# A change to a kernel

A Trainium2 kernel in raw Bass. Each change is traced through the code before it is run; then its result is given, and at the end why.

## The inputs

The reference program's inputs, by name, type and shape:

~~~text
x: float32 [3125, 256]
src: int32 [100000]
dst: int32 [100000]
node_type_24: int32 [3125]
L0_gnn_emb: float32 [24, 256]
L0_gnn_le_W1: float32 [1024, 512]
L0_gnn_le_b1: float32 [1024]
L0_gnn_ln_g: float32 [1024]
L0_gnn_ln_b: float32 [1024]
L0_gnn_le_W2: float32 [256, 1024]
L0_gnn_le_b2: float32 [256]
L0_gnn_W1: float32 [256, 256]
L0_gnn_al1: float32 [4, 64]
L0_gnn_ar1: float32 [4, 64]
L0_gnn_b1: float32 [256]
L0_gnn_W2: float32 [256, 256]
L0_gnn_al2: float32 [4, 64]
L0_gnn_ar2: float32 [4, 64]
L0_gnn_b2: float32 [256]
L0_ffn_gate_w: float32 [256, 8]
L0_ffn_gate_b: float32 [8]
L0_ffn_w1: float32 [8, 256, 1024]
L0_ffn_b1: float32 [8, 1024]
L0_ffn_w2: float32 [8, 1024, 256]
L0_ffn_b2: float32 [8, 256]
L1_gnn_W_w: float32 [256, 256]
L1_gnn_W_b: float32 [256]
L1_gnn_U_w: float32 [256, 256]
L1_gnn_U_b: float32 [256]
L1_gnn_V_w: float32 [256, 256]
L1_gnn_V_b: float32 [256]
L1_gnn_attn_l: float32 [256]
L1_gnn_attn_r: float32 [256]
L1_gnn_gamma: float32 [256]
L1_gnn_beta: float32 [256]
L1_ffn_W1: float32 [256, 1024]
L1_ffn_b1: float32 [1024]
L1_ffn_Wg: float32 [1024, 8]
L1_ffn_bg: float32 [8]
L1_ffn_Wd: float32 [8, 1024, 256]
L1_ffn_bd: float32 [8, 256]
~~~

## The kernel

This version passes the check below. Parts that the changes do not touch are left out, as marked.

~~~python
from contextlib import ExitStack
import numpy as np
import concourse.bass as bass
from concourse import mybir
F32 = mybir.dt.float32
BF16 = mybir.dt.bfloat16
I32 = mybir.dt.int32
U32 = mybir.dt.uint32
ALU = mybir.AluOpType
ACT = mybir.ActivationFunctionType
AX = mybir.AxisListType
ds = bass.ds
P = 128
N = 3125
D = 256
NB = -(-N // P)
NP = NB * P
TAIL = N - (NB - 1) * P
E = 100000
EC = -(-E // P)
ET = 4
EG = ET * P
NG = (E + NB * (EG - 1)) // EG
UN = 4
NG = -(-NG // UN) * UN
GC = -(-NG // P)
H = 4
# ... lines 28 to 36 left out
NT = (N + NE * (P - 1)) // P
TW = D + H
# ... lines 39 to 47 left out
DC = 512
MT = P // H
NQ = -(-HW // MT)
NDC = -(-N // DC)
# ... lines 52 to 58 stand in the diff
RING = 12
QP = 32
ST = 3 * QP
NR = -(-NB * QC * H // P)
BIG = float(2.0 ** 100)
# ... lines 64 to 96 left out
    def sb(name, shape, dt=F32):
        return ctx.enter_context(nc.sbuf_tensor(stage + name, shape, dt))
# ... lines 99 to 106 left out
    def sem(name):
        sems.append(nc.alloc_semaphore(stage + name))
        return sems[-1]
    return sb, ps, sem
def ln_stats(nc, v, act_std, X, mv, st, rstd, s_st, s_var, s_std, eps):
    with v.Fori(0, NB) as b:
        nc.vector.bn_stats(st[:, ds(b * 6, 6)], X[:, ds(b * D, D)]).then_inc(s_st, 1)
    v.wait_ge(s_st, NB)
    ln_finish(nc, v, mv, st, rstd, s_st, s_var, s_std, eps, NB)
def ln_finish(nc, v, mv, st, rstd, s_st, s_var, s_std, eps, base=0):
# ... lines 117 to 120 left out
    nc.vector.tensor_scalar(rstd[:, :], var, float(eps), None, ALU.add).then_inc(s_var, 1)
# ... lines 122 to 127 left out
def stage_setup(nc, C, A):
    with ExitStack() as ctx:
        sb, ps, sem = alloc(nc, ctx, "setup_")
        srcs = sb("srcs", [P, EC], I32)
        dsts = sb("dsts", [P, EC], I32)
        pairs = sb("pairs", [P, EC, 2], I32)
        padpair = sb("padpair", [1, P * QC, 2], I32)
        dstf = sb("dstf", [P, EC])
        dstn = sb("dstn", [P, EC], I32)
        below = C.below
        junk = sb("junk", [P, 2, EC])
# ... lines 139 to 159 left out
        full = E // EC
        rest = E - full * EC
        with nc.Block() as block:
            @block.sync
            def _(sp):
                sp.wait_ge(s_z, 4)
                sp.dma_start(dsts[0:full, :], A["dst"][0:full * EC].rearrange("(p c) -> p c", c=EC)).then_inc(s_e, 16)
                sp.dma_start(dsts[full:full + 1, 0:rest], A["dst"][full * EC:E].rearrange("(p c) -> p c", p=1)).then_inc(s_e, 16)
                sp.dma_start(srcs[0:full, :], A["src"][0:full * EC].rearrange("(p c) -> p c", c=EC)).then_inc(s_e, 16)
                sp.dma_start(srcs[full:full + 1, 0:rest], A["src"][full * EC:E].rearrange("(p c) -> p c", p=1)).then_inc(s_e, 16)
                sp.dma_start(dstn[0:full, :], A["dst"][1:full * EC + 1].rearrange("(p c) -> p c", c=EC)).then_inc(s_next, 16)
                sp.dma_start(dstn[full:full + 1, 0:rest - 1], A["dst"][full * EC + 1:E].rearrange("(p c) -> p c", p=1)).then_inc(s_next, 16)
                sp.wait_ge(s_pr, 2)
                sp.dma_start(C.edges[0:P * EC, :].rearrange("(p c) t -> p (c t)", c=EC), pairs[:, :, :].rearrange("p c t -> p (c t)")).then_inc(s_pair, 16)
                sp.dma_start(C.edges[P * EC:C.edge_rows, :].rearrange("(a c) t -> a (c t)", a=1), padpair[0:1, 0:C.edge_rows - P * EC, :].rearrange("p c t -> p (c t)")).then_inc(s_pair, 16)
# ... lines 175 to 184 left out
            def _(act):
                act.wait_ge(s_pool, 3)
                act.dma_start(C.X[:, 0:(NB - 1) * D].rearrange("p (b d) -> p b d", d=D),
                              A["x"][0:(NB - 1) * P, :].rearrange("(b p) d -> p b d", p=P)).then_inc(s_x, 16)
                act.dma_start(C.X[0:TAIL, (NB - 1) * D:NB * D], A["x"][(NB - 1) * P:N, :]).then_inc(s_x, 16)
# ... lines 190 to 193 left out
            def _(gp):
                nc.gpsimd.memset(C.X[:, (NB - 1) * D:NB * D], 0.0).then_inc(s_pool, 1)
# ... lines 196 to 280 left out
        sb, ps, sem = alloc(nc, ctx, "sort_")
# ... lines 282 to 286 left out
        to = [sb(f"to{k}", [P, 1], I32) for k in range(2)]
# ... lines 288 to 361 left out
        sb, ps, sem = alloc(nc, ctx, "encode_")
# ... lines 363 to 565 left out
        sb, ps, sem = alloc(nc, ctx, "count_")
# ... lines 567 to 686 left out
def stage_scores(nc, C, layer):
    with ExitStack() as ctx:
        sb, ps, sem = alloc(nc, ctx, f"scores{layer}_")
# ... lines 690 to 697 left out
        with nc.Block() as block:
# ... lines 699 to 704 left out
            def _(v):
# ... lines 706 to 719 left out
                most = lim[:, 0:H].unsqueeze(1).broadcast_to([P, NB, H])
# ... lines 721 to 750 left out
def stage_attend_dense(nc, C, layer):
    with ExitStack() as ctx:
        sb, ps, sem = alloc(nc, ctx, f"dense{layer}_")
        B = [sb(f"B{k}", [P, DC // P, H, P]) for k in range(2)]
        W = [sb(f"W{k}", [P, H, DC]) for k in range(2)]
        part = sb("part", [P, NQ, DC])
# ... lines 757 to 764 left out
        with nc.Block() as block:
            @block.sync
            def _(sp):
                with when_near(C, sp, 1):
                    for c in range(NDC):
                        if c >= 2:
                            sp.wait_ge(s_used, c - 1)
                        rows = C.rise_d[c * (DC // P) * H:(c * (DC // P) + blocks(c)) * H, :]
# ... lines 773 to 798 left out
            def _(act):
                with when_near(C, act, 1):
# ... lines 801 to 807 left out
                    def keep(c):
                        for b in range(blocks(c)):
                            u = c * (DC // P) + b
                            rows = min(P, width(c) - b * P)
# ... lines 812 to 822 left out
            def _(pe):
                with when_near(C, pe, 1):
                    def turn(c, b):
                        u = c * (DC // P) + b
                        rows = min(P, width(c) - b * P)
# ... lines 828 to 852 left out
def stage_attend(nc, C, table, layer):
    with ExitStack() as ctx:
        sb, ps, sem = alloc(nc, ctx, f"attend{layer}_")
        ix = [sb(f"ix{k}", [P, ET, 2], I32) for k in range(UN)]
        G = [sb(f"G{k}", [P, ET, TW]) for k in range(UN)]
# ... lines 858 to 872 left out
        s_g = [sem(f"s_g{k}") for k in range(UN)]
        s_use = sem("s_use"); s_init = sem("s_init"); s_sel = sem("s_sel"); s_go = sem("s_go")
        s_dl = sem("s_dl"); s_oh = sem("s_oh"); s_T = sem("s_T"); s_cp = sem("s_cp"); s_bc = sem("s_bc")
# ... lines 876 to 880 left out
        with nc.Block() as block:
# ... lines 882 to 896 left out
            def _(gp):
                with when_near(C, gp, 0):
# ... lines 899 to 902 left out
                    with gp.Fori(0, NG // UN) as i:
                        for k in range(UN):
                            hold(gp, s_ix[k], i * 16 + 16, s_go)
                            for j in range(ET):
                                gp.indirect_dma_start(out=G[k][:, j, :], out_offset=None, in_=table[:, :],
                                                      in_offset=bass.IndirectOffsetOnAxis(ap=ix[k][:, j, 0:1], axis=0)).then_inc(s_g[k], 16)
# ... lines 909 to 1065 left out
def stage_between(nc, C, A):
    with ExitStack() as ctx:
        sb, ps, sem = alloc(nc, ctx, "between_")
# ... lines 1069 to 1074 left out
        s_t = sem("s_t"); s_tc = sem("s_tc"); s_f = sem("s_f"); s_row = sem("s_row")
# ... lines 1076 to 1137 left out
def stage_route(nc, C, A):
    with ExitStack() as ctx:
        sb, ps, sem = alloc(nc, ctx, "route_")
# ... lines 1141 to 1151 left out
        slf = sb("slf", [P, NB]); sloti = sb("sloti", [P, NB], I32); vali = sb("vali", [P, NB], I32); val = sb("val", [P, NB])
        p_t = ps("p_tr", [P, 512]); p_l = ps("p_l", [P, 512]); p_c = ps("p_c", [P, 2, 512])
        s_w = sem("s_w"); s_pl = sem("s_pl"); s_v = sem("s_v"); s_a = sem("s_a"); s_st = sem("s_st"); s_var = sem("s_var"); s_std = sem("s_std")
        s_xa = sem("s_xa"); s_t = sem("s_t"); s_tc = sem("s_tc"); s_l = sem("s_l"); s_lc = sem("s_lc"); s_one = sem("s_one"); s_cs = sem("s_cs")
        s_ex0 = sem("s_ex0"); s_ex1 = sem("s_ex1"); s_slot = sem("s_slot"); s_sc = sem("s_sc")
        with nc.Block() as block:
# ... lines 1158 to 1163 left out
            def _(gp):
# ... lines 1165 to 1170 left out
                for b in range(NB):
                    gp.indirect_dma_start(out=C.ffn_in[:, :], out_offset=bass.IndirectOffsetOnAxis(ap=sloti[:, b:b + 1], axis=0),
                                          in_=xa[b][:, :], in_offset=None, bounds_check=NE * CS - 1, oob_is_err=False).then_inc(s_sc, 16)
                gp.wait_ge(s_sc, 16 * NB)
            @block.vector
            def _(v):
# ... lines 1177 to 1183 left out
                with v.Fori(0, NB) as b:
                    a = C.acc[:, ds(b * H * HW, H * HW)].rearrange("p (h d) -> p h d", h=H)[:, :, 0:HD]
                    x = C.X[:, ds(b * D, D)]
                    v.wait_ge(s_a, b * 4)
                    nc.vector.tensor_tensor(t1[:, :].rearrange("p (h d) -> p h d", h=H), a, den[:, ds(b * H, H)].unsqueeze(2).broadcast_to([P, H, HD]), ALU.mult).then_inc(s_a, 1)
# ... lines 1189 to 1196 left out
                for b in range(NB):
                    nc.vector.tensor_scalar(xa[b][:, :], C.X[:, b * D:b * D + D], mv[:, 2 * b:2 * b + 1], rstd[:, b:b + 1], ALU.subtract, ALU.mult).then_inc(s_xa, 1)
                v.wait_ge(s_pl, 3)
                nc.vector.tensor_scalar(val[:, :], vali[:, :], float(N), None, ALU.is_lt).then_inc(s_v, 1)
                v.wait_ge(s_l, NB)
                nc.vector.tensor_tensor(lg[:, :, :], p_l[:, 0:NB * NE].rearrange("p (b e) -> p b e", e=NE),
                                        gb[:, :].unsqueeze(1).broadcast_to([P, NB, NE]), ALU.add).then_inc(s_lc, NB)
# ... lines 1204 to 1209 left out
                nc.vector.tensor_tensor(ex[:, :, :], lg[:, :, :], mx8[:, :, 0:1].broadcast_to([P, NB, NE]), ALU.subtract).then_inc(s_ex0, 1)
# ... lines 1211 to 1213 left out
                nc.vector.tensor_tensor(one[:, :, :], C.iota[:, 0:NE].unsqueeze(1).broadcast_to([P, NB, NE]),
                                        ixf[:, :].unsqueeze(2).broadcast_to([P, NB, NE]), ALU.is_equal).then_inc(s_v, 1)
                v.wait_ge(s_v, 6)
                nc.vector.tensor_tensor(one[:, :, :], one[:, :, :], val[:, :].unsqueeze(2).broadcast_to([P, NB, NE]), ALU.mult).then_inc(s_one, 1)
                v.wait_ge(s_ex1, 1)
                nc.vector.tensor_reduce(sm[:, :], ex[:, :, :], AX.X, ALU.add).then_inc(s_v, 1)
# ... lines 1220 to 1227 left out
                nc.vector.tensor_tensor(pos3[:, :, :], run[:, :, :].rearrange("p e b -> p b e"), tot[:, :, :], ALU.subtract).then_inc(s_v, 1)
# ... lines 1229 to 1233 left out
                nc.vector.tensor_reduce(pos[:, :], pos3[:, :, :], AX.X, ALU.add).then_inc(s_v, 1)
                nc.vector.tensor_scalar(base[:, :], ixf[:, :], float(CS), None, ALU.mult).then_inc(s_v, 1)
                v.wait_ge(s_v, 14 + NE)
                nc.vector.scalar_tensor_tensor(out=kept[:, :], in0=pos[:, :], scalar=float(CAP), in1=val[:, :], op0=ALU.is_lt, op1=ALU.mult).then_inc(s_v, 1)
                nc.vector.tensor_tensor(slf[:, :], base[:, :], pos[:, :], ALU.add).then_inc(s_v, 1)
                v.wait_ge(s_v, 16 + NE)
                nc.vector.tensor_scalar(drop[:, :], kept[:, :], float(-NE * CS), float(NE * CS), ALU.mult, ALU.add).then_inc(s_v, 1)
                nc.vector.tensor_tensor(C.gate[:, :], sm[:, :], kept[:, :], ALU.mult).then_inc(s_v, 1)
                v.wait_ge(s_v, 18 + NE)
                nc.vector.tensor_tensor(sloti[:, :], slf[:, :], drop[:, :], ALU.add).then_inc(s_slot, 1)
                nc.vector.tensor_scalar(pos[:, :], pos[:, :], float(CAP - 1), None, ALU.min).then_inc(s_v, 1)
# ... lines 1245 to 1247 left out
            def _(act):
                ln_sqrt(nc, act, rstd, s_var, s_std)
                for b in range(NB):
                    act.wait_ge(s_t, b + 1)
# ... lines 1252 to 1255 left out
            def _(pe):
                pe.wait_ge(s_w, 48)
                for b in range(NB):
# ... lines 1259 to 1263 left out
                    t.then_inc(s_t, 1)
# ... lines 1265 to 1274 left out
def stage_experts(nc, C, A):
    with ExitStack() as ctx:
        sb, ps, sem = alloc(nc, ctx, "experts_")
# ... lines 1278 to 1284 left out
        p_t = ps("p_te", [P, KC, CS]); p_h = ps("p_he", [P, 2, 512]); p_y = ps("p_ye", [P, 2, 512])
        s_b = sem("s_b"); s_in = [sem(f"s_in{k}") for k in range(2)]; s_t = sem("s_t"); s_tc = sem("s_tc")
        s_h = sem("s_h"); s_hc = sem("s_hc"); s_y = sem("s_y"); s_yc = sem("s_yc"); s_yd = [sem(f"s_yd{k}") for k in range(2)]
        dst = sb("edst", [P, EC], I32); dstf = sb("edstf", [P, EC]); junk = [sb(f"ejunk{k}", [P, EC]) for k in range(2)]
# ... lines 1289 to 1297 stand in the diff
        full = E // EC
        rest = E - full * EC
        def load_quarter(eng, q, s_ix):
            off = eng.value_load(edge0i[0:1, q:q + 1], min_val=0, max_val=E)
            eng.dma_start(C.ixq[:, q, :, :].rearrange("p c t -> p (c t)"),
                          C.edges[ds(off, P * QR), :].rearrange("(p c) t -> p (c t)", c=QR)).then_inc(s_ix, 16)
# ... lines 1304 to 1306 left out
        with nc.Block() as block:
            @block.sync
            def _(sp):
# ... lines 1310 to 1320 left out
                sp.dma_start(dst[0:full, :], A["dst"][0:full * EC].rearrange("(p c) -> p c", c=EC)).then_inc(s_dst, 16)
                sp.dma_start(dst[full:full + 1, 0:rest], A["dst"][full * EC:E].rearrange("(p c) -> p c", p=1)).then_inc(s_dst, 16)
                for e in range(2, NE):
                    body(e, e % 2)
                    if e == NE - 2:
                        sp.wait_ge(s_edge0, 1)
                        for q in range(0, QN // 4):
                            load_quarter(sp, q, s_ix)
                for q in range(QN // 4, QN // 2):
                    load_quarter(sp, q, s_ix)
                sp.wait_ge(s_ix, 16 * (QN // 2))
            @block.gpsimd
            def _(gp):
                nc.gpsimd.iota(basei[:, :], pattern=[[P // H, QN]], base=0, channel_multiplier=0).then_inc(s_base, 1)
                nc.gpsimd.iota(sloti[:, :], pattern=[[0, 1]], base=0, channel_multiplier=1).then_inc(s_base, 1)
                def body(e, k):
                    gp.wait_ge(s_yc, e * TS + TS)
# ... lines 1338 to 1347 stand in the diff
                    load_quarter(gp, q, s_ixg)
                body(NE - 2, 0)
                for q in range(QN * 3 // 4, QN):
                    load_quarter(gp, q, s_ixg)
                body(NE - 1, 1)
                gp.wait_ge(s_yd[0], 16 * NE // 2)
                gp.wait_ge(s_yd[1], 16 * NE // 2)
            @block.vector
            def _(v):
                nc.vector.memset(dst[:, :], -1).then_inc(s_fill, 1)
# ... lines 1358 to 1364 stand in the diff
                nc.vector.tensor_copy(dstf[:, :], dst[:, :]).then_inc(s_q, 1)
                v.wait_ge(s_q, 4)
                done = [0]
                def boundaries(n):
                    for b in range(done[0] + 1, min(QB, done[0] + n + 1)):
                        if b >= 3:
                            v.wait_ge(s_cnt, b - 2)
                        nc.vector.tensor_scalar(junk[b % 2][:, :], dstf[:, :], float(b * P // H), 0.0, ALU.is_ge, ALU.add,
                                                accum_out=below[:, b:b + 1]).then_inc(s_cnt, 1)
                        done[0] = b
                def starts():
                    v.wait_ge(s_tot, 1)
                    nc.vector.tensor_scalar(edge0[:, :], p_q[:, 0:QN + 1], -1.0, float(E), ALU.mult, ALU.add).then_inc(s_q, 1)
                    v.wait_ge(s_q, 5)
                    nc.vector.memset(edge0[:, 0:1], 0.0).then_inc(s_q, 1)
                    v.wait_ge(s_q, 6)
                    nc.vector.tensor_copy(edge0i[:, :], edge0[0:1, 0:QN]).then_inc(s_edge0, 1)
                    nc.vector.tensor_tensor(size[:, :], edge0[:, 1:QN + 1], edge0[:, 0:QN], ALU.subtract).then_inc(s_q, 1)
# ... lines 1383 to 1414 stand in the diff
                        v.wait_ge(s_yd[k], (e - k) * 8)
                    for t in range(TS):
                        v.wait_ge(s_y, e * TS + t + 1)
                        nc.vector.tensor_tensor(y[k][:, t, :], p_y[:, t % 2, 0:D], b2[:, ds(e * D, D)], ALU.add).then_inc(s_yc, 1)
                        boundaries(1)
                    if e == 4:
                        starts()
                experts(v, body)
# ... lines 1423 to 1432 stand in the diff
                def body(e, k):
                    act.wait_ge(s_t, e + 1)
                    nc.scalar.copy(xT[:, :, :], p_t[:, :, :]).then_inc(s_tc, 1)
# ... lines 1436 to 1440 left out
            def _(pe):
                def body(e, k):
# ... lines 1443 to 1449 left out
                    m.then_inc(s_t, 1)
# ... lines 1451 to 1464 left out
                    if e == 4:
                        pe.wait_ge(s_q, 2)
                        pe.wait_ge(s_cnt, QB - 1)
                        nc.tensor.matmul(p_q[:, 0:QN + 1], onesq[:, :], below[:, :], start=True, stop=True).then_inc(s_tot, 1)
                experts(pe, body)
def stage_gated_in(nc, C, A):
    with ExitStack() as ctx:
        sb, ps, sem = alloc(nc, ctx, "gated_in_")
# ... lines 1473 to 1485 left out
        s_one = sem("s_one"); s_xn = sem("s_xn"); s_t = sem("s_t"); s_tc = sem("s_tc"); s_a = sem("s_a"); s_row = sem("s_row"); s_x = sem("s_x")
        s_rowd = [sem(f"s_rowd{k}") for k in range(2)]
        dlb = sb("dlb", [P, NB * QC * H], BF16); dlT = sb("dlT", [P, NR, P], BF16); p_d = ps("p_dg", [P, NR, P], BF16)
        s_db = sem("s_db"); s_dT = sem("s_dT"); s_dc = sem("s_dc"); s_dw = sem("s_dw")
        with nc.Block() as block:
            @block.sync
            def _(sp):
# ... lines 1493 to 1497 left out
                rest = NB * QC * H - (NR - 1) * P
                sp.dma_start(C.dlr_d[0:(NR - 1) * P, :].rearrange("(n p) e -> p n e", p=P), dlT[:, 0:NR - 1, :]).then_inc(s_dw, 16)
                sp.dma_start(C.dlr_d[(NR - 1) * P:NB * QC * H, :], dlT[0:rest, NR - 1, :]).then_inc(s_dw, 16)
                def back(b, k):
                    sp.wait_ge(s_row, b * 4 + 4)
                    sp.dma_start(C.tab3[ds(b * P, P), :], row[k][:, :]).then_inc(s_rowd[k], 16)
# ... lines 1504 to 1518 left out
            def _(gp):
                def split(b, k):
# ... lines 1521 to 1523 left out
                    for s in range(3):
                        part = wp[k][:, s, :]
                        nc.gpsimd.tensor_copy(part, wf[k][:, :]).then_inc(s_sp, 1)
                        if s < 2:
                            hold(gp, s_sp, b * 5 + s * 2 + 1, s_spg)
                            nc.gpsimd.tensor_tensor(wf[k][:, :], wf[k][:, :], part, ALU.subtract).then_inc(s_sp, 1)
                            gp.wait_ge(s_sp, b * 5 + s * 2 + 2)
                def gather(b):
                    from_step(4, gp, s_ya, b, b - 3)
                    gp.indirect_dma_start(out=yb[b % 4][:, :], out_offset=None, in_=C.ffn_out[:, :],
                                          in_offset=bass.IndirectOffsetOnAxis(ap=C.back[:, b:b + 1], axis=0)).then_inc(s_yb[b % 4], 16)
                late = 6
                nc.gpsimd.memset(b3S[:, :], 0.0).then_inc(s_bs, 1)
                for b in range(NB + late):
                    if b == late - 2:
# ... lines 1539 to 1542 left out
                        nc.gpsimd.tensor_tensor(b3[:, :], b3[:, :], b3S[0:1, :], ALU.subtract).then_inc(s_bs, 1)
# ... lines 1544 to 1547 left out
                        nc.gpsimd.tensor_tensor(b3[:, :], b3[:, :], b3m[:, :], ALU.subtract).then_inc(s_bs, 1)
# ... lines 1549 to 1555 left out
            def _(v):
                nc.vector.memset(onesS[:, :], 1.0).then_inc(s_one, 1)
                def add_experts(b):
                    yk = yb[b % 4]
                    x = C.X[:, b * D:b * D + D]
# ... lines 1561 to 1579 left out
                def front(b, k):
# ... lines 1581 to 1584 left out
                    nc.vector.tensor_scalar(xn[k][:, :], C.X[:, ds(b * D, D)], mv[:, ds(b * 2, 1)], rstd[:, ds(b, 1)],
                                            ALU.subtract, ALU.mult).then_inc(s_xn, 1)
                def back(b, k):
                    x = C.X[:, ds(b * D, D)]
# ... lines 1589 to 1610 left out
            def _(act):
                nc.scalar.copy(dlb[:, :].rearrange("p (b i j) -> p b i j", i=QC, j=H), C.dlq[:, :, :].rearrange("p (b j) i -> p b i j", j=H)).then_inc(s_db, 1)
                act.wait_ge(s_dT, 1)
                nc.scalar.copy(dlT[:, 0:NR - 1, :], p_d[:, 0:NR - 1, :]).then_inc(s_dc, 1)
                rest = NB * QC * H - (NR - 1) * P
# ... lines 1616 to 1619 left out
                def back(b, k):
                    act.wait_ge(s_t, b + 1)
# ... lines 1622 to 1624 left out
            def _(pe):
                pe.wait_ge(s_db, 1)
                for n in range(NR):
                    w = min(P, NB * QC * H - n * P)
# ... lines 1629 to 1633 left out
                def back(b, k):
# ... lines 1635 to 1640 left out
                    t.then_inc(s_t, 1)
# ... lines 1642 to 1649 left out
def when_even(C, eng, want):
    return eng.If(eng.value_load(C.even[0:1, 0:1], min_val=0, max_val=1) == want)
def stage_strips(nc, C, A):
    with ExitStack() as ctx:
        sb, ps, sem = alloc(nc, ctx, "strips_")
        G = [sb(f"G{k}", [P, H, 2 * D]) for k in range(RING)]
# ... lines 1656 to 1658 left out
        tv = [sb(f"tv{k}", [P, H, D]) for k in range(2)]; wrs = [sb(f"wrs{k}", [ST, H, D], BF16) for k in range(3)]
        sv = [sb(f"sv{k}", [P, H, 2 * D]) for k in range(2)]
        total = sb("total", [P, 2 * D]); h = total[:, 0:D]; den = total[:, D:2 * D]; U = [sb(f"U{k}", [P, D]) for k in range(2)]
        gam = sb("gam", [P, D]); bet = sb("bet", [P, D]); w1 = sb("w1", [P, KC, F]); wgt = sb("wg", [P, FC, NE]); bg = sb("bg", [P, NE])
        b1S = sb("b1S", [ST, F], BF16); onesS = sb("onesS", [ST, P], BF16)
        st = sb("st", [P, 6]); mv = sb("mv", [P, 2]); rstd = sb("rstd", [P, 1]); st2 = sb("st2", [P, 6]); mv2 = sb("mv2", [P, 2]); rstd2 = sb("rstd2", [P, 1])
        xn = [sb(f"xn{k}", [P, D]) for k in range(2)]; xT = sb("xT", [P, KC * P]); HT = sb("HT", [P, F])
        b1 = HT[0:1, :]; b1m = total[0:1, :].bitcast(BF16)
# ... lines 1667 to 1684 stand in the diff
                    group(g)
                b, i = divmod(g, QC)
                for back in (3, 2, 1):
                    if 0 <= b - back < NB:
                        tail(b - back, i + (back - 1) * QC)
        with nc.Block() as block:
            @block.sync
            def _(sp):
                with when_even(C, sp, 1):
# ... lines 1694 to 1718 left out
                    for g in range(RR, (NB + 2) * QC):
                        if g < NG4:
                            load_row(g)
                        b, i = divmod(g - 5, QC)
                        if i == 0 and b + 2 < NB:
                            if b >= 1:
                                sp.wait_ge(s_b, b * QC)
# ... lines 1726 to 1729 left out
                        b, i = divmod(g - 7, QC)
# ... lines 1731 to 1733 left out
                    for k in range(2):
                        sp.wait_ge(s_xfd[k], 16 * ((NB + 1 - k) // 2))
            @block.gpsimd
            def _(gp):
# ... lines 1738 to 1749 stand in the diff
                    def masks(g):
                        b, i = divmod(g, QC)
                        v.wait_ge(s_row[g % RR], 16 * (g // RR + 1))
                        if g >= 2:
# ... lines 1754 to 1757 left out
                        nc.vector.tensor_tensor(oh[g % 4][:, :, :], C.iota[:, 0:QP].unsqueeze(1).broadcast_to([P, H, QP]),
                                                C.dlq[:, b * H:(b + 1) * H, i:i + 1].broadcast_to([P, H, QP]), ALU.is_equal).then_inc(s_oh, 1)
                    nc.vector.tensor_tensor(ipt[:, :], C.ident[0:ST, :], C.iota[0:ST, :], ALU.mult).then_inc(s_ip, 1)
                    v.wait_ge(s_ip, 1)
                    nc.vector.tensor_reduce(ip[:, :], ipt[:, :], AX.X, ALU.add).then_inc(s_ip, 1)
                    v.wait_ge(s_ip, 2)
                    for s in range(1, 3):
# ... lines 1765 to 1775 stand in the diff
                        if g + 2 < NG4:
                            masks(g + 2)
# ... lines 1778 to 1784 stand in the diff
                            v.wait_ge(s_tot, 2 * b + 2)
                            nc.vector.reciprocal(den, den).then_inc(s_d, 1)
                            v.wait_ge(s_d, 4 * b + 1)
                            nc.vector.tensor_tensor(h, h, den, ALU.mult).then_inc(s_d, 1)
# ... lines 1789 to 1797 left out
                        if i == 3:
# ... lines 1799 to 1802 left out
                            nc.vector.scalar_tensor_tensor(out=h, in0=h, scalar=mv[:, 0:1], in1=gam[:, :], op0=ALU.subtract, op1=ALU.mult).then_inc(s_q, 1)
# ... lines 1804 to 1815 left out
                        if i == QC + 3:
# ... lines 1817 to 1822 left out
                            nc.vector.tensor_scalar(xn[b % 2][:, :], x, mv2[:, 0:1], rstd2[:, 0:1], ALU.subtract, ALU.mult).then_inc(s_xn, 1)
                        if i == 2 * QC + 5:
# ... lines 1825 to 1834 left out
                    nc.vector.tensor_tensor(b1, b1, b1S[0:1, :], ALU.subtract).then_inc(s_bs, 1)
# ... lines 1836 to 1839 left out
                    nc.vector.tensor_tensor(b1, b1, b1m, ALU.subtract).then_inc(s_bs, 1)
# ... lines 1841 to 1845 left out
            def _(act):
                with when_even(C, act, 1):
                    def group(g):
                        act.wait_ge(s_t, g + 1)
                        if g >= 1:
                            act.wait_ge(s_use, g)
                        nc.scalar.activation(p_s[:, 0:wide(g), :], tv[g % 2][:, 0:wide(g), :], ACT.Sigmoid).then_inc(s_s2, 1)
                        if g >= 2:
                            act.wait_ge(s_sg, g - 1)
                        nc.scalar.activation(sv[g % 2][:, 0:wide(g), D:2 * D], tv[g % 2][:, 0:wide(g), :], ACT.Sigmoid).then_inc(s_s, 1)
                    def tail(b, i):
                        if i == 0:
                            act.wait_ge(s_sg, (b + 1) * QC)
# ... lines 1859 to 1865 left out
                        if i == QC + 2:
                            act.wait_ge(s_var2, b + 1)
                            nc.scalar.activation(rstd2[:, :], rstd2[:, :], ACT.Sqrt).then_inc(s_std2, 1)
                        if i == QC + 4:
# ... lines 1870 to 1873 left out
                        if i == 2 * QC + 2:
# ... lines 1875 to 1881 left out
            def _(pe):
                with when_even(C, pe, 1):
                    def expand(g):
                        b = g // QC
                        pe.wait_ge(s_oT, g + 1)
                        if g % QC == 0:
                            pe.wait_ge(s_wr[b % 3], 48 * (b // 3 + 1))
                        if g >= 1:
                            pe.wait_ge(s_t, g)
                        for j in range(H):
                            t = nc.tensor.matmul(p_b[:, j % wide(g), :], ohT[g % 2][:, j * P:j * P + P], wrs[b % 3][:, j, :],
                                                 start=(j < wide(g)), stop=(wide(g) == H or j == H - 1))
                        t.then_inc(s_b, 1)
                    def sums(g):
                        b, i = divmod(g, QC)
                        pe.wait_ge(s_use, g + 1)
# ... lines 1898 to 1901 left out
                        for j in range(H):
                            t = nc.tensor.matmul(p_sg[j * QP:(j + 1) * QP, :], oh[g % 4][:, j, :], sv[g % 2][:, j % wide(g), :],
                                                 start=(i == 0), stop=(i == QC - 1), tile_position=(0, j * QP))
# ... lines 1905 to 1909 left out
                    def tail(b, i):
                        if i == QC + 4:
# ... lines 1912 to 1915 left out
                        if i in (QC + 6, QC + 7):
                            a = i - QC - 6
# ... lines 1918 to 1936 left out
def stage_gated(nc, C):
    with ExitStack() as ctx:
        sb, ps, sem = alloc(nc, ctx, "gated_")
        C.acc3 = sb("acc3", [P, NB * 2 * D]); C.wr3 = sb("wr3", [P, NB * 3 * D], BF16)
        C.ix = sb("ixall", [P, NG * ET, 2], I32); C.dl = sb("dlall", [P, NG * ET])
        s_wr = sem("s_wr"); s_ix = sem("s_ix"); s_dl = sem("s_dl"); s_store = sem("s_store")
        G = [sb(f"G{k}", [P, ET, 2 * D]) for k in range(UN)]
# ... lines 1944 to 1946 left out
        tv = sb("tv", [P, ET, D])
        sv = [sb(f"sv{k}", [P, ET, 2 * D]) for k in range(2)]
        p_oT = [ps(f"p_oT{k}", [P, 1024], BF16) for k in range(2)]; p_b = [ps(f"p_b{k}", [P, ET, D]) for k in range(2)]
        p_sg = [ps(f"p_sg{k}", [P, 2 * D]) for k in range(2)]
        s_g = [sem(f"s_g{k}") for k in range(UN)]
# ... lines 1952 to 1965 left out
        with nc.Block() as block:
# ... lines 1967 to 1980 left out
            def _(gp):
                with when_even(C, gp, 0):
                    gp.wait_ge(s_ix, 16 * NG)
                    for g in range(NG):
                        if g >= UN:
                            gp.wait_ge(s_use, g - UN + 1)
                        for j in range(ET):
                            gp.indirect_dma_start(out=G[g % UN][:, j, :], out_offset=None, in_=C.tab3[:, :],
                                                  in_offset=bass.IndirectOffsetOnAxis(ap=C.ix[:, g * ET + j, 0:1], axis=0)).then_inc(s_g[g % UN], 16)
# ... lines 1990 to 2080 left out
        sb, ps, sem = alloc(nc, ctx, "dense_")
# ... lines 2082 to 2084 left out
        C.xf = sb("xf", [P, NB * D])
# ... lines 2086 to 2115 left out
        sb, ps, sem = alloc(nc, ctx, "gate_")
# ... lines 2117 to 2268 left out
def dense_route(nc, C, A, w1, b1, Wd, bd, pr, slot, expert, s_wd, s_we):
    with ExitStack() as ctx:
        sb, ps, sem = alloc(nc, ctx, "pick_")
# ... lines 2272 to 2276 left out
        past = sb("past", [P, NT, NE]); pastn = sb("pastn", [P, NT])
# ... lines 2278 to 2280 left out
        s_m = sem("s_m"); s_e0 = sem("s_e0"); s_e1 = sem("s_e1"); s_v = sem("s_v"); s_pl = sem("s_pl"); s_one = sem("s_one"); s_cs = sem("s_cs")
# ... lines 2282 to 2373 left out
def dense_tiles(nc, C, w1, b1, Wd, bd, ones1, expert, s_we):
    with ExitStack() as ctx:
        sb, ps, sem = alloc(nc, ctx, "tiles_")
# ... lines 2377 to 2380 left out
        s_x = [sem(f"s_x{k}") for k in range(4)]; s_t = sem("s_t"); s_tc = sem("s_tc"); s_h = sem("s_h"); s_hc = sem("s_hc")
        s_one = sem("s_one"); s_y = sem("s_y"); s_yc = sem("s_yc"); s_yd = [sem(f"s_yd{k}") for k in range(2)]
        matmuls, copy_x, gelu = hidden_loops(nc, w1, b1, xT, HT, p_t, p_h, s_t, s_tc, s_h, s_hc, s_y)
        with nc.Block() as block:
            @block.sync
            def _(sp):
                def load(t, k):
                    from_step(4, sp, s_t, t, t - 3)
# ... lines 2389 to 2410 left out
            def _(pe):
                pe.wait_ge(s_one, 1)
                pe.wait_ge(s_we, 16)
                def front(t, k):
# ... lines 2415 to 2418 left out
                    m.then_inc(s_t, 1)
# ... lines 2420 to 2432 left out
def dense_out(nc, C, pr, slot, out):
    with ExitStack() as ctx:
        sb, ps, sem = alloc(nc, ctx, "out_")
        y = [sb(f"y{b}", [P, D]) for b in range(4)]
        s_y = [sem(f"s_y{k}") for k in range(4)]; s_x = sem("s_x"); s_out = sem("s_out")
        part = 5
        with nc.Block() as block:
            @block.gpsimd
            def _(gp):
                for b in range(NB):
                    if b >= 4:
                        gp.wait_ge(s_x, b - 3)
                    gp.indirect_dma_start(out=y[b % 4][:, :], out_offset=None, in_=C.ys_d[:, :],
                                          in_offset=bass.IndirectOffsetOnAxis(ap=slot[:, b:b + 1], axis=0)).then_inc(s_y[b % 4], 16)
            @block.vector
            def _(v):
                for b in range(NB):
                    x = C.X[:, b * D:b * D + D]
# ... lines 2451 to 2453 left out
            def _(sp):
                stores = 0
                for lo in range(0, NB - 1, part):
                    hi = min(lo + part, NB - 1)
                    sp.wait_ge(s_x, hi)
                    sp.dma_start(out[lo * P:hi * P, :].rearrange("(b p) d -> p b d", p=P),
                                 C.X[:, lo * D:hi * D].rearrange("p (b d) -> p b d", d=D)).then_inc(s_out, 16)
                    stores += 1
                sp.wait_ge(s_x, NB)
                sp.dma_start(out[(NB - 1) * P:N, :], C.X[0:TAIL, (NB - 1) * D:NB * D]).then_inc(s_out, 16)
                sp.wait_ge(s_out, 16 * (stores + 1))
def build(nc, A, out):
    C = Consts()
    C.edge_rows = P * EC + P * QC
    def dram(name, shape, dt=F32):
        return nc.dram_tensor(name, shape, dt, kind="Internal").ap()
    C.edges = dram("edges_d", (C.edge_rows, 2), I32)
    C.gtab_d = dram("gtab_d", (2, GC * P), I32)
    C.tab1 = dram("tab1_d", (NP, TW))
    C.tab2 = dram("tab2_d", (NP, TW))
    C.tab3 = dram("tab3_d", (NP, 2 * D))
    C.rise_d = dram("rise_d", (NB * H, P))
    C.u_d = dram("u_d", (NP, D))
    C.wr_d = dram("wr_d", (3, NP, D), BF16)
    C.xf_d = dram("xf_d", (NP, D))
    C.dlr_d = dram("dlr_d", (NB * QC * H, P), BF16)
    C.agg_d = dram("agg_d", (NP, 2 * D))
    C.xs_d = dram("xs_d", (NT * P, D))
    C.ys_d = dram("ys_d", (NT * P, D))
    C.ffn_in = dram("ffn_in_d", (NE * CS, D))
    C.ffn_out = dram("ffn_out_d", (NE * CS, D))
    with ExitStack() as ctx:
        sb, ps, sem = alloc(nc, ctx)
        C.X = sb("X", [P, NB * D])
        C.ident = sb("ident", [P, P]); C.bigi = sb("bigi", [P, P], BF16); C.identb = sb("identb", [P, P], BF16); C.iota = sb("iota", [P, P]); C.lab = sb("lab", [P, NB])
        C.gofs = sb("gofs", [1, GC * P], I32); C.gblk = sb("gblk_r", [1, GC * P], I32)
        C.gblkb = sb("gblkb", [P, GC * P], I32); C.gbase = sb("gbase", [P, GC * P])
        C.gate = sb("gate", [P, NB]); C.back = sb("back", [P, NB], I32)
        C.unsorted = sb("unsorted", [P, 1], I32); C.even = sb("even", [P, 1], I32)
# ... lines 2493 to 2514 left out
                stage_attend(nc, C, C.tab2, 2)
            stage_route(nc, C, A)
        sb, ps, sem = alloc(nc, ctx)
# ... lines 2518 to 2524 stand in the diff
        stage_gated(nc, C)
        stage_gate(nc, C, A)
        stage_dense(nc, C, A, out)
def laid_out(inputs):
# ... lines 2529 to 2535 left out
    return {
# ... lines 2537 to 2543 left out
        "w3": np.concatenate([a["L1_gnn_W_w"], a["L1_gnn_U_w"], a["L1_gnn_V_w"]], axis=1),
# ... lines 2545 to 2563 left out
~~~

## The check

Each version is built for the chip and then run in the instruction-level simulator with its race detector on. The run must end, and the outputs must be finite and agree with the reference within bounds. A version can fail by a data race, a semaphore race, a deadlock, NaN or inf, wrong values, a read of memory that it has not written, or a refusal by the build. The simulator fills memory that was never written with NaN and refuses most reads of bytes that still belong to an earlier tile. The race detector takes semaphore waits and drains, with what follows from them, as order. Queue order serves between TensorE's matmuls and transposes, except in the row-tile case below; on another engine it does not order a compute instruction's write after an earlier compute instruction's read, whatever the distance. It also counts as data races, when nothing orders them, two engines on one PSUM bank and 32-partition quadrant, reads included; two matmuls from different row tiles of one tiling mode into one bank and quadrant; and two Pool instructions in which different Q7 cores both read or both write the same 16 partitions, the cores being counted from each operand's start partition. A wait on an engine's compute instruction covers its earlier compute instructions. Most reads of SBUF or PSUM bytes last written under another tensor's name are refused, padding included.

## Change 1, to the kernel above

~~~diff
--- before.py
+++ after.py
@@ -52,7 +52,8 @@
 SLOPE = 0.2
 QN = NB * H
 QR = 8
-QC = QR + 1
+QM = 2
+QC = QR + QM
 QB = -(-N // 32)
 NG4 = NB * QC
 RR = 4
@@ -1289,9 +1290,9 @@
         below = sb("ebelow", [P, QN + 1]); onesq = sb("eonesq", [P, P]); edge0 = sb("edge0", [P, QN + 1]); edge0i = sb("edge0i", [1, QN], I32)
         size = sb("esize", [P, QN]); most = sb("emost", [P, 1]); ok = sb("eok", [P, 1])
         basei = sb("ebasei", [P, QN], I32); base = sb("ebase", [P, QN])
-        sloti = sb("esloti", [P, 1], I32); slot = sb("eslot", [P, 1]); over = sb("eover", [P, QN]); ends = sb("eends", [P, QN]); upto = sb("eupto", [P, QN])
+        sloti = sb("esloti", [P, 1], I32); slot = sb("eslot", [P, QM]); over = sb("eover", [P, QN]); ends = sb("eends", [P, QN]); upto = sb("eupto", [P, QN])
         lead = sb("elead", [P, QN]); first = sb("efirst", [P, QN]); jump = sb("ejump", [P, QN]); past = sb("epast", [P, QN]); full4 = sb("efull4", [P, NB])
-        none = sb("enone", [P, NB]); where = sb("ewhere", [P, NB]); wherei = sb("ewherei", [P, NB], I32)
+        none = sb("enone", [P, NB]); where = sb("ewhere", [P, NB]); wherei = sb("ewherei", [P, QM, NB], I32)
         p_q = ps("p_q", [P, 512])
         s_dst = sem("s_dst"); s_fill = sem("s_fill"); s_base = sem("s_base"); s_q = sem("s_q"); s_cnt = sem("s_cnt"); s_tot = sem("s_tot")
         s_edge0 = sem("s_edge0"); s_ix = sem("s_ix"); s_ixg = sem("s_ixg"); s_dl = sem("s_dl"); s_m = sem("s_m"); s_where = sem("s_where"); s_mixed = sem("s_mixed")
@@ -1338,10 +1339,11 @@
                     gp.dma_start(C.ffn_out[ds(e * CS, CS), :].rearrange("(t p) d -> p t d", p=P), y[k][:, :, :]).then_inc(s_yd[k], 16)
                 for e in range(NE - 3):
                     body(e, e % 2)
-                gp.wait_ge(s_where, 1)
-                for b in range(NB):
-                    gp.indirect_dma_start(out=C.mixed[:, b, :], out_offset=None, in_=C.edges[:, :],
-                                          in_offset=bass.IndirectOffsetOnAxis(ap=wherei[:, b:b + 1], axis=0)).then_inc(s_mixed, 16)
+                gp.wait_ge(s_where, QM)
+                for m in range(QM):
+                    for b in range(NB):
+                        gp.indirect_dma_start(out=C.mixed[:, m, b, :], out_offset=None, in_=C.edges[:, :],
+                                              in_offset=bass.IndirectOffsetOnAxis(ap=wherei[:, m, b:b + 1], axis=0)).then_inc(s_mixed, 16)
                 body(NE - 3, (NE - 3) % 2)
                 gp.wait_ge(s_edge0, 1)
                 for q in range(QN // 2, QN * 3 // 4):
@@ -1358,7 +1360,8 @@
                 nc.vector.memset(onesq[:, :], 1.0).then_inc(s_q, 1)
                 nc.vector.memset(below[:, :], 0.0).then_inc(s_q, 1)
                 v.wait_ge(s_base, 2)
-                nc.vector.tensor_copy(slot[:, :], sloti[:, :]).then_inc(s_m, 1)
+                for m in range(QM):
+                    nc.vector.tensor_scalar(slot[:, m:m + 1], sloti[:, :], float(m * P), None, ALU.add).then_inc(s_m, 1)
                 nc.vector.tensor_copy(base[:, :], basei[:, :]).then_inc(s_q, 1)
                 v.wait_ge(s_b, 32)
                 v.wait_ge(s_dst, 32)
@@ -1383,32 +1386,35 @@
                     v.wait_ge(s_q, 7)
                     by = lambda t: t[:, :].rearrange("p (b j) -> p b j", j=H)
                     nc.vector.tensor_scalar(over[:, :], size[:, :], float(-P * QR), 0.0, ALU.add, ALU.max).then_inc(s_m, 1)
-                    v.wait_ge(s_m, 2)
+                    v.wait_ge(s_m, QM + 1)
                     nc.vector.tensor_tensor_scan(ends[:, :], over[:, :], over[:, :], 0.0, ALU.add, ALU.bypass).then_inc(s_m, 1)
-                    v.wait_ge(s_m, 3)
+                    v.wait_ge(s_m, QM + 2)
                     nc.vector.tensor_tensor(upto[:, :], ends[:, :], over[:, :], ALU.subtract).then_inc(s_m, 1)
-                    v.wait_ge(s_m, 4)
+                    v.wait_ge(s_m, QM + 3)
                     nc.vector.tensor_tensor(by(lead), by(upto), by(upto)[:, :, 0:1].broadcast_to([P, NB, H]), ALU.subtract).then_inc(s_m, 1)
                     nc.vector.tensor_tensor(full4[:, :], by(ends)[:, :, H - 1], by(upto)[:, :, 0], ALU.subtract).then_inc(s_m, 1)
-                    v.wait_ge(s_m, 6)
+                    v.wait_ge(s_m, QM + 5)
                     nc.vector.scalar_tensor_tensor(out=first[:, :], in0=edge0[:, 0:QN], scalar=float(P * QR), in1=lead[:, :], op0=ALU.add, op1=ALU.subtract).then_inc(s_m, 1)
-                    nc.vector.tensor_scalar(past[:, :], lead[:, :], slot[:, 0:1], None, ALU.is_le).then_inc(s_m, 1)
-                    nc.vector.tensor_scalar(none[:, :], full4[:, :], slot[:, 0:1], float(P * EC), ALU.is_le, ALU.mult).then_inc(s_m, 1)
-                    v.wait_ge(s_m, 9)
+                    v.wait_ge(s_m, QM + 6)
                     nc.vector.tensor_copy(by(jump)[:, :, 0], by(first)[:, :, 0]).then_inc(s_m, 1)
                     nc.vector.tensor_tensor(by(jump)[:, :, 1:H], by(first)[:, :, 1:H], by(first)[:, :, 0:H - 1], ALU.subtract).then_inc(s_m, 1)
-                    v.wait_ge(s_m, 11)
-                    nc.vector.tensor_tensor(jump[:, :], jump[:, :], past[:, :], ALU.mult).then_inc(s_m, 1)
-                    v.wait_ge(s_m, 12)
-                    nc.vector.tensor_reduce(where[:, :], by(jump), AX.X, ALU.add).then_inc(s_m, 1)
-                    v.wait_ge(s_m, 13)
-                    nc.vector.tensor_scalar(where[:, :], where[:, :], slot[:, 0:1], float(P * EC), ALU.add, ALU.min).then_inc(s_m, 1)
-                    v.wait_ge(s_m, 14)
-                    nc.vector.tensor_tensor(wherei[:, :], where[:, :], none[:, :], ALU.max).then_inc(s_where, 1)
+                    for m in range(QM):
+                        base_m = QM + 8 + m * 5
+                        nc.vector.tensor_scalar(past[:, :], lead[:, :], slot[:, m:m + 1], None, ALU.is_le).then_inc(s_m, 1)
+                        nc.vector.tensor_scalar(none[:, :], full4[:, :], slot[:, m:m + 1], float(P * EC), ALU.is_le, ALU.mult).then_inc(s_m, 1)
+                        v.wait_ge(s_m, base_m + 2)
+                        nc.vector.tensor_tensor(past[:, :], jump[:, :], past[:, :], ALU.mult).then_inc(s_m, 1)
+                        v.wait_ge(s_m, base_m + 3)
+                        nc.vector.tensor_reduce(where[:, :], by(past), AX.X, ALU.add).then_inc(s_m, 1)
+                        v.wait_ge(s_m, base_m + 4)
+                        nc.vector.tensor_scalar(where[:, :], where[:, :], slot[:, m:m + 1], float(P * EC), ALU.add, ALU.min).then_inc(s_m, 1)
+                        v.wait_ge(s_m, base_m + 5)
+                        nc.vector.tensor_tensor(wherei[:, m, :], where[:, :], none[:, :], ALU.max).then_inc(s_where, 1)
+                        v.wait_ge(s_where, m + 1)
                     nc.vector.tensor_reduce(most[:, :], full4[:, :], AX.X, ALU.max).then_inc(s_q, 1)
                     nc.vector.tensor_scalar(ok[:, :], C.unsorted[:, :], 0.0, None, ALU.is_equal).then_inc(s_q, 1)
                     v.wait_ge(s_q, 9)
-                    nc.vector.scalar_tensor_tensor(out=C.even[:, :], in0=most[:, :], scalar=float(P), in1=ok[:, :], op0=ALU.is_le, op1=ALU.mult).then_inc(s_q, 1)
+                    nc.vector.scalar_tensor_tensor(out=C.even[:, :], in0=most[:, :], scalar=float(P * QM), in1=ok[:, :], op0=ALU.is_le, op1=ALU.mult).then_inc(s_q, 1)
                 def body(e, k):
                     boundaries(17)
                     if e >= 2:
@@ -1423,10 +1429,11 @@
                 v.wait_ge(s_ix, 16 * (QN // 2))
                 v.wait_ge(s_ixg, 16 * (QN - QN // 2))
                 nc.vector.tensor_tensor(C.dlq[:, :, 0:QR], C.ixq[:, :, :, 1], base[:, :].unsqueeze(2).broadcast_to([P, QN, QR]), ALU.subtract).then_inc(s_dl, 1)
-                v.wait_ge(s_mixed, 16 * NB)
-                nc.vector.tensor_tensor(C.dlq[:, :, QR].rearrange("p (b j) -> p b j", j=H), C.mixed[:, :, 1:2].broadcast_to([P, NB, H]),
-                                        base[:, :].rearrange("p (b j) -> p b j", j=H), ALU.subtract).then_inc(s_dl, 1)
-                v.wait_ge(s_dl, 2)
+                v.wait_ge(s_mixed, 16 * QM * NB)
+                for m in range(QM):
+                    nc.vector.tensor_tensor(C.dlq[:, :, QR + m].rearrange("p (b j) -> p b j", j=H), C.mixed[:, m, :, 1:2].broadcast_to([P, NB, H]),
+                                            base[:, :].rearrange("p (b j) -> p b j", j=H), ALU.subtract).then_inc(s_dl, 1)
+                v.wait_ge(s_dl, 1 + QM)
             @block.scalar
             def _(act):
                 act.wait_ge(s_b, 32)
@@ -1667,18 +1674,32 @@
         p_tl = ps("p_tl", [P, 512])[:, 0:KC * P]; p_b = ps("p_b", [P, H, D]); p_s = ps("p_s", [P, H, D])
         p_sg = ps("p_sg", [P, 2 * D]); p_h = ps("p_h", [P, F])
         s_g = [sem(f"s_g{k}") for k in range(RING)]
+        s_gm = [sem(f"s_gm{k}") for k in range(RING)]
         s_row = [sem(f"s_row{k}") for k in range(RR)]; s_ip = sem("s_ip"); s_wr = [sem(f"s_wr{k}") for k in range(3)]; s_oT = sem("s_oT"); s_oh = sem("s_oh"); s_b = sem("s_b"); s_t = sem("s_t")
         s_s = sem("s_s"); s_s2 = sem("s_s2"); s_use = sem("s_use"); s_sg = sem("s_sg"); s_tot = sem("s_tot")
         s_u = [sem(f"s_u{k}") for k in range(2)]; s_w = sem("s_w"); s_b1 = sem("s_b1"); s_bs = sem("s_bs"); s_d = sem("s_d"); s_ur = sem("s_ur"); s_var = sem("s_var"); s_std = sem("s_std")
         s_q = sem("s_q"); s_var2 = sem("s_var2"); s_std2 = sem("s_std2"); s_n = sem("s_n"); s_xn = sem("s_xn"); s_xfd = [sem(f"s_xfd{k}") for k in range(2)]
         s_t2 = sem("s_t2"); s_tc = sem("s_tc"); s_h = sem("s_h"); s_he = sem("s_he"); s_l = sem("s_l"); s_lg = sem("s_lg")
+        BS = QR + 1
         def strips(g):
             b, i = divmod(g, QC)
             return min(H, QB - b * H) if i < QR else 1
         def wide(g):
             return H if g % QC < QR else 1
+        def slot(g):
+            b, i = divmod(g, QC)
+            return b * BS + min(i, QR)
+        def part(g):
+            return max(g % QC - QR, 0)
+        def arrived(g):
+            return s_g[slot(g) % RING] if part(g) == 0 else s_gm[slot(g) % RING]
+        def last_user(n):
+            b, i = divmod(n, BS)
+            return b * QC + (i if i < QR else QC - 1)
         def landed(g):
-            return 16 * sum(strips(n) for n in range(g % RING, g + 1, RING))
+            return 16 * sum(strips(n) for n in range(g + 1) if arrived(n) is arrived(g))
+        def rows(g):
+            return G[slot(g) % RING][:, part(g):part(g) + wide(g), :]
         def each_step(group, tail):
             for g in range(NG4 + 3 * QC):
                 if g < NG4:
@@ -1738,12 +1759,13 @@
                 with when_even(C, gp, 1):
                     for g in range(NG4):
                         b, i = divmod(g, QC)
-                        if g >= RING:
-                            gp.wait_ge(s_use, g - RING + 1)
+                        n = slot(g)
+                        if n >= RING and i <= QR:
+                            gp.wait_ge(s_use, last_user(n - RING) + 1)
                         for j in range(strips(g)):
-                            index = C.ixq[:, b * H + j, i, 0:1] if i < QR else C.mixed[:, b, 0:1]
-                            gp.indirect_dma_start(out=G[g % RING][:, j, :], out_offset=None, in_=C.tab3[:, :],
-                                                  in_offset=bass.IndirectOffsetOnAxis(ap=index, axis=0)).then_inc(s_g[g % RING], 16)
+                            index = C.ixq[:, b * H + j, i, 0:1] if i < QR else C.mixed[:, i - QR, b, 0:1]
+                            gp.indirect_dma_start(out=G[n % RING][:, part(g) + j, :], out_offset=None, in_=C.tab3[:, :],
+                                                  in_offset=bass.IndirectOffsetOnAxis(ap=index, axis=0)).then_inc(arrived(g), 16)
             @block.vector
             def _(v):
                 with when_even(C, v, 1):
@@ -1765,11 +1787,11 @@
                         nc.vector.tensor_scalar(ip[s * QP:(s + 1) * QP, :], ip[s * QP:(s + 1) * QP, :], float(-s * QP), None, ALU.add).then_inc(s_ip, 1)
                     v.wait_ge(s_ip, 4)
                     def add(g):
-                        v.wait_ge(s_g[g % RING], landed(g))
+                        v.wait_ge(arrived(g), landed(g))
                         v.wait_ge(s_b, g + 1)
                         if g >= 2:
                             v.wait_ge(s_s, g - 1)
-                        nc.vector.tensor_tensor(tv[g % 2][:, 0:wide(g), :], G[g % RING][:, 0:wide(g), 0:D], p_b[:, 0:wide(g), :], ALU.add).then_inc(s_t, 1)
+                        nc.vector.tensor_tensor(tv[g % 2][:, 0:wide(g), :], rows(g)[:, :, 0:D], p_b[:, 0:wide(g), :], ALU.add).then_inc(s_t, 1)
                     def group(g):
                         if g + 1 < NG4:
                             add(g + 1)
@@ -1778,7 +1800,7 @@
                         v.wait_ge(s_s2, g + 1)
                         if g >= 2:
                             v.wait_ge(s_sg, g - 1)
-                        nc.vector.tensor_tensor(sv[g % 2][:, 0:wide(g), 0:D], G[g % RING][:, 0:wide(g), D:2 * D], p_s[:, 0:wide(g), :], ALU.mult).then_inc(s_use, 1)
+                        nc.vector.tensor_tensor(sv[g % 2][:, 0:wide(g), 0:D], rows(g)[:, :, D:2 * D], p_s[:, 0:wide(g), :], ALU.mult).then_inc(s_use, 1)
                     def tail(b, i):
                         x = C.X[:, b * D:(b + 1) * D]
                         if i == 1:
@@ -2518,7 +2540,7 @@
         C.lg = sb("lg", [P, NB, NE])
         with ExitStack() as second:
             sb, ps, sem = alloc(nc, second)
-            C.ixq = sb("ixq", [P, QN, QR, 2], I32); C.mixed = sb("mixed", [P, NB, 2], I32); C.dlq = sb("dlq", [P, QN, QC])
+            C.ixq = sb("ixq", [P, QN, QR, 2], I32); C.mixed = sb("mixed", [P, QM, NB, 2], I32); C.dlq = sb("dlq", [P, QN, QC])
             stage_experts(nc, C, A)
             stage_gated_in(nc, C, A)
             stage_strips(nc, C, A)
~~~

### Trace

1. The hunks in order.
 - Constants: `QM = 2`, `QC = QR + QM`, so QC goes 9 to 10. NB = 25, QN = 100, QB = 98, NG4 = 250.
 - Experts tiles: `slot` becomes [P, 2], `wherei` becomes [P, 2, 25].
 - Experts Pool: waits `s_where` 2, then issues 50 gathers into `C.mixed[:, m, b, :]` on `s_mixed`.
 - Experts Vector: two `slot` writes, renumbered `s_m`, a loop over m, the threshold `P * QM`, two mixed `dlq` columns.
 - Strips: 12 semaphores `s_gm`, helpers `slot`, `part`, `arrived`, `last_user`, `landed`, `rows`.
 - Strips Pool and Vector: G is addressed by slot, arrival is waited through `arrived(g)`.
 - `C.mixed` becomes [P, 2, 25, 2] and `C.dlq` [P, 100, 10] through QC.

2. Which printed sizes follow QC? `NR = -(-NB * QC * H // P)`: 1000/128 gives 8, and 900/128 also gave 8. `p_d` [P, 8, 128] bf16 is 2048 bytes, still one bank. The remainder `NB * QC * H - (NR - 1) * P` is 104, where it was 4; `dlT[0:rest, NR - 1, :]` and `w = min(P, ...)` follow it. `dlb` holds 1000 columns and the act copy uses `i=QC, j=H`. `edge_rows` = 100096 + 1280 = 101376. A quarter load starts at most at 100000 and ends before 101024, inside. `padpair` has 1280 entries and its store takes exactly 1280. Its fill is in left-out lines.

3. Does the `s_m` count agree? The two `slot` writes give 2. `over` gives 3, waited as `QM + 1`. `ends` 4, waited; `upto` 5, waited; `lead` and `full4` 7, waited as `QM + 5`; `first` 8, waited as `QM + 6`; the two `jump` writes 10. For m = 0, base_m = 10: `past`, `none` give 12, waited; product 13, waited; reduce 14, waited; `where` update 15, waited. For m = 1, base_m = 15, and the same pattern ends at 20. Every read of a fresh tile has its wait; `jump` is covered by the wait for 12.

4. Vector queue order does not protect a write after a read, so what of reuse in m = 1? `past` is read by m = 0's reduce, covered by the wait for 14. `where` and `none` are read by the `wherei` write, which increments `s_where`; `v.wait_ge(s_where, m + 1)` stands before the next trip. `jump` is no longer overwritten, since the product goes to `past`, so m = 1 gets the original differences. The in-place product has the same address for input and output.

5. Are the indices right? The jumps with lead ≤ slot telescope to `first` of the last such strip, and first + slot = edge0 + 1024 + (slot − lead). With m = 1, slots are 128 to 255. Take leads 0, 40, 90, 150 and full4 = 170: slot 160 picks strip 3, its overflow item 10. Slot 200 gets none = 100096, and max selects the padding row, inside 101376. Ties from empty strips pick the last strip; where that is past the end, `none` wins. The new guard, most ≤ 256, matches two columns of 128 partitions.

6. Mixed gathers: Pool waits for both `s_where` increments, and each gather has its own destination. Fifty gathers give 800, and Vector waits `16 * QM * NB` = 800 before reading. `C.mixed[:, m, :, 1:2]` is [P, 25, 1] broadcast to [P, 25, 4], matching the rearranged column QR + m. Both `dlq` writes and the quarter write land before `s_dl` ≥ 3. `starts()` waits on nothing that Pool issues after its `s_where` wait, so no cycle arises there. The `slot` writes read int32 and write fp32 in SBUF, legal on VectorE.

7. Ring mapping by hand. g = 0..7 map to slots 0..7, g = 8 to slot 8 part 0, g = 9 to slot 8 part 1, g = 10 to slot 9, g = 13 to slot 12. At g = 13 Pool waits `s_use` ≥ last_user(0)+1 = 1. At g = 22 slot is 2*9+2 = 20, last_user(8) = 9, so the wait is 10: both parts of the old mixed slot are used. At g = 18, slot 17 waits for last_user(5)+1 = 6 and g = 19 skips the wait.

8. Is the skip at g = 19 a race? It writes row 1 of G[5], read earlier by g = 5. Pool already waited for `s_use` ≥ 6 at g = 18, which orders both. Group 18 reads only row 0 and group 19 only row 1 by `rows(g)`, so the second gather does not touch bytes that group 18 reads. Closed by `if n >= RING and i <= QR`.

9. Can increments from different gathers satisfy one wait? The Trainium skill's DMA page warns that two DMAs in flight on one semaphore can fill each other's count. Parts 0 and 1 of one slot can be in flight together, but use `s_g[8]` and `s_gm[8]`. For g = 8 `landed` is 16 and for g = 9 it is 16 on the other. Slot 20 (g = 22) on `s_g[8]`: 16 + 64 = 80. A later tenant starts only after the former's last use, which followed full arrival. `is` compares elements of the same lists, so identity holds.

10. Last block: b = 24, slots 216..224 (ring 0..8), strips = 2 for i < 8, while `wide` is 4. Rows 2 and 3 are stale but were written by earlier full slots: every ring index takes a four-strip slot at some time. If the former tenant was mixed, the one before it wrote them, and Vector waited for it. Values stay finite and strips 98, 99 have edge0 = E, so their masks find padding.

11. Two consecutive one-wide groups are new. `expand` for g = 9 writes `p_b[:, 0]` after `s_t` ≥ 9, that is after `add(8)` read it. `p_s` is rewritten after `s_use` ≥ g, and `sv[g % 2]` after `s_sg`. `sums` starts at i = 0 and stops at `QC - 1` = 9. Pool never blocks ahead of Vector: the needed user lies at least 12 slots behind.

12. Tail schedule: steps are QC + 3, 2 * QC + 5 and so on, so relative distances hold and each block gains one idle step. Sync runs to 27 * 10 = 270; its g − 7 boundary for b = 26 falls at 267, within range. The wait bodies are left out there.

13. Space: strips grows by 400 (`dlq`) and 200 (`mixed`) bytes per partition; setup by 1024, experts by about 700 with the shared tiles. G is unchanged. The totals cannot be formed. The strips stage prints 63 semaphores by itself; `alloc`'s release is left out. The new names `rows`, `part`, `slot` meet no printed rebinding in the strips scope.

14. Weighing: no fault found. The riskiest access is the second mixed gather into row 1 of an occupied ring slot; the preceding group's wait on `last_user(n - RING) + 1`, with `s_gm` for arrival, closes it. What remains is space and left-out tail lines. The forecast is a pass.

Verdict before the run: it passes the check (chance of passing: 83 in 100).

### Result

The version passed the check.

## Why change 1 passed

A near version failed with a semaphore race:

~~~text
SemaphoreRace: DVE (I-29472) waits for semaphore $108 strips_s_g8 >= 16, which can be met by Pool (I-26730) (incremented it to 16) and also by Pool (I-26733) (incremented it to 32): on hardware the wait may pass after either.
~~~

From that version to this one:

~~~diff
--- before.py
+++ after.py
@@ -1675,4 +1675,5 @@
         p_sg = ps("p_sg", [P, 2 * D]); p_h = ps("p_h", [P, F])
         s_g = [sem(f"s_g{k}") for k in range(RING)]
+        s_gm = [sem(f"s_gm{k}") for k in range(RING)]
         s_row = [sem(f"s_row{k}") for k in range(RR)]; s_ip = sem("s_ip"); s_wr = [sem(f"s_wr{k}") for k in range(3)]; s_oT = sem("s_oT"); s_oh = sem("s_oh"); s_b = sem("s_b"); s_t = sem("s_t")
         s_s = sem("s_s"); s_s2 = sem("s_s2"); s_use = sem("s_use"); s_sg = sem("s_sg"); s_tot = sem("s_tot")
@@ -1691,9 +1692,11 @@
         def part(g):
             return max(g % QC - QR, 0)
+        def arrived(g):
+            return s_g[slot(g) % RING] if part(g) == 0 else s_gm[slot(g) % RING]
         def last_user(n):
             b, i = divmod(n, BS)
             return b * QC + (i if i < QR else QC - 1)
         def landed(g):
-            return 16 * sum(strips(n) for n in range(g + 1) if slot(n) % RING == slot(g) % RING)
+            return 16 * sum(strips(n) for n in range(g + 1) if arrived(n) is arrived(g))
         def rows(g):
             return G[slot(g) % RING][:, part(g):part(g) + wide(g), :]
@@ -1763,5 +1766,5 @@
                             index = C.ixq[:, b * H + j, i, 0:1] if i < QR else C.mixed[:, i - QR, b, 0:1]
                             gp.indirect_dma_start(out=G[n % RING][:, part(g) + j, :], out_offset=None, in_=C.tab3[:, :],
-                                                  in_offset=bass.IndirectOffsetOnAxis(ap=index, axis=0)).then_inc(s_g[n % RING], 16)
+                                                  in_offset=bass.IndirectOffsetOnAxis(ap=index, axis=0)).then_inc(arrived(g), 16)
             @block.vector
             def _(v):
@@ -1785,5 +1788,5 @@
                     v.wait_ge(s_ip, 4)
                     def add(g):
-                        v.wait_ge(s_g[slot(g) % RING], landed(g))
+                        v.wait_ge(arrived(g), landed(g))
                         v.wait_ge(s_b, g + 1)
                         if g >= 2:
~~~

The easiest place to break is the ring slot that two mixed gathers now share. Groups 8 and 9 both map to slot 8: group 8 fills row 0 and group 9 fills row 1. No wait in Pool's code for the first gather's arrival stands between the two, so both DMAs can be in flight together.

In the near version both incremented `s_g[n % RING]`, and `add(8)` waited for 16 on it. The message says just this: `strips_s_g8 >= 16` "can be met by Pool (I-26730)" and "also by Pool (I-26733)". The ids are likely the gathers of groups 8 and 9. The rule comes from the message and from the Trainium skill's DMA page: engines of one DMA finish independently, so two DMAs in flight on one semaphore can fill each other's count.

`return s_g[slot(g) % RING] if part(g) == 0 else s_gm[slot(g) % RING]` gives part 1 its own semaphore. The increment, the wait and `landed` all use `arrived`, so group 8 waits for 16 on `s_g[8]` and group 9 for 16 on `s_gm[8]`. The next tenant, group 22, first waits for `s_use` 10 through `last_user(8) + 1`, and its target is 16 + 64 = 80. The four gathers of a full group may share one semaphore, because its wait asks for their full total.

The trace in hindsight. The forecast was right. Step 9 decided it: it named the shared count between parts 0 and 1 and closed it with the split semaphores, which is the near version's failure. Steps 7 and 8 correctly closed slot reuse and the skipped wait at group 19. The result settles the open doubts of step 13 about space and semaphores, and those of steps 2 and 12 about the unseen padding fill and tail or sync waits, as far as the check goes. Those parts rested on left-out lines. How the kernel behaves on a chip: not run.

To carry over. When a change lets a second DMA start into the same ring slot before the first one's arrival has been waited for, check that each arrival waited for separately has its own semaphore and that the wait's target counts only that semaphore's increments.
